# A change to a kernel

A Trainium2 kernel in raw Bass. Each change is traced through the code before it is run; then its result is given, and at the end why.

## The inputs

From the reference program:

~~~python
kernel_name = 'mk_adj_resnorm_d1_adj_r2_cad4e9'
_drawn_inputs = setup_inputs
def setup_inputs(seed: int=0):
    np.random.seed(seed)
    _w = jnp.asarray
    def _rec_inputs():
        import jax
        import jax.numpy as jnp
        _gk = jax.random.key(seed)
        x = -0.0002928 + 1 * jax.random.normal(jax.random.fold_in(_gk, 1), (4096, 256), jnp.float32)
        _a = jax.random.bernoulli(jax.random.fold_in(_gk, 2), 0.000488281, (4096, 4096))
        _af = _a.astype(jnp.float32)
        adj = _af
        return (x, adj)
    x, adj = _rec_inputs()
    def _L0_gnn_setup():
        import jax, jax.numpy as jnp
        import numpy as np
        SIZE_U = 2048
        SIZE_V = 2048
        N = SIZE_U + SIZE_V
        C_IN = 256
        C_OUT = 256
        EDGE_P = 0.005
        LEAKY_SLOPE = 0.01
        def _xavier_uniform(key, shape):
            fan_in, fan_out = shape
            lim = float(np.sqrt(6.0 / (fan_in + fan_out)))
            return jax.random.uniform(key, shape, jnp.float32, minval=-lim, maxval=lim)
        key = jax.random.key(seed)
        k1, k2, k3, k4 = jax.random.split(key, 4)
        x = jax.random.normal(k1, (N, C_IN), jnp.float32)
        adj = (jax.random.uniform(k2, (N, N)) < EDGE_P).astype(jnp.float32)
        weightr = _xavier_uniform(k3, (C_IN, C_OUT))
        weightd = _xavier_uniform(k4, (C_IN, C_OUT))
        bias = jnp.zeros((C_OUT,), jnp.float32)
        return {'x': x, 'adj': adj, 'weightr': weightr, 'weightd': weightd, 'bias': bias}
    _L0_gnn_all = _L0_gnn_setup()
    _L0_gnn_in = {k: v for k, v in _L0_gnn_all.items() if k in ('weightr', 'weightd', 'bias')}
    del _L0_gnn_all
    return {'x': x, 'adj': adj, 'L0_gnn_weightr': _L0_gnn_in['weightr'], 'L0_gnn_weightd': _L0_gnn_in['weightd'], 'L0_gnn_bias': _L0_gnn_in['bias']}
def setup_inputs(seed=0):
    import zlib
    import numpy as np
    out = dict(_drawn_inputs(seed))
    spreads = {'L0_gnn_bias': (0.0, 0.1)}
    factors = {}
    for name, (base, spread) in spreads.items():
        noise = np.random.default_rng([zlib.crc32(name.encode()), seed]).standard_normal(out[name].shape)
        drawn = base * np.exp(spread * noise) if base else spread * noise
        out[name] = jnp.asarray(drawn.astype(out[name].dtype))
    for name, factor in factors.items():
        out[name] = (out[name] * factor).astype(out[name].dtype)
    return out
~~~

## The kernel

This version passes the check below. Parts that the changes do not touch are left out, as marked.

~~~python
import concourse.bass as bass
from concourse import mybir
from contextlib import ExitStack
N = 4096
C = 256
P = 128
TILES = N // P
HALF = TILES // 2
KC = C // P
GROUP = 4
GROUPS = TILES // GROUP
SLOPE = 0.01
EPS = 1e-5
WIDTHS = (1280, 1408, 1408)
NS = len(WIDTHS)
STARTS = tuple(sum(WIDTHS[:s]) for s in range(NS))
K = 8
KS = K + 1
PAY = K + 2
ROW = N + NS * K
BATCH = 4
BATCHES = TILES // BATCH
BP = BATCH * NS
RAW = 3
CAP = 4
LIST_LAG = 6
TABLE_LAG = 3
RING = 24
S_RING = 20
DIAGS = 12
Y_BUFS = 8
AFTER = 3
Z_PAIRS = 8
U_AHEAD = 2
S_AHEAD = 12
def make_plan():
    lists_at = [BATCH * (R // BATCH) + LIST_LAG for R in range(TILES)]
    table_at = [(STARTS[s] + WIDTHS[s]) // P + TABLE_LAG - 1 for s in range(NS)]
    todo = {R: [0, 1] for R in range(0, TILES, 2)}
    order, visits = [], []
    for t in range(TILES):
        now, seen = [], []
        for R, left in todo.items():
            near = [s for s in left if t >= max(table_at[s], lists_at[R])]
            if near == [0] and lists_at[R] >= table_at[1]:
                near = []
            if near and len(now) + 2 * len(near) <= CAP:
                now += [(R + v, s) for v in range(2) for s in near]
                seen += [(R + v, tuple(near)) for v in range(2)]
                todo[R] = [s for s in left if s not in near]
        order.append(now)
        visits.append(seen)
    full = [R + v for R, left in todo.items() if left for v in range(2)]
    rest = [R for R in range(TILES) if R not in full]
    ends = rest + full
    first = [(R, s) for R in full for s in todo[R // 2 * 2]]
    late = [(R, NS - 1) for R in rest] + first + [(R, NS - 1) for R in full]
    lasts = {R: (*todo[R // 2 * 2], NS - 1) for R in ends}
    return order, late, visits, ends, lasts
def sparse_path(nc, ctx, x, adj, wr, wd, bias, out, flag):
    f32 = mybir.dt.float32
    f16 = mybir.dt.float16
    bf16 = mybir.dt.bfloat16
    u32 = mybir.dt.uint32
    ALU = mybir.AluOpType
    ACT = mybir.ActivationFunctionType
    AX = mybir.AxisListType
    def sb(name, shape, dt=f32):
        return ctx.enter_context(nc.sbuf_tensor("s_" + name, shape, dt))
    def sem(name):
        return ctx.enter_context(nc.semaphore("s_" + name))
    GATHERS, LATE, VISITS, ENDS, LASTS = make_plan()
    N_EARLY = sum(map(len, VISITS))
    def visits_of(t):
        return VISITS[t] if 0 <= t < TILES else []
    stage_segs = [visit for now in VISITS for visit in now] + [(R, LASTS[R]) for R in ENDS]
    earlier = [max((m for m in range(k) if stage_segs[m][0] == R), default=-1) for k, (R, _) in enumerate(stage_segs)]
    stage_of = {(R, s): k for k, (R, segs) in enumerate(stage_segs) for s in segs}
    ringed = [g for now in GATHERS + [LATE] for g in now]
    place = {g: n for n, g in enumerate(ringed)}
    built = [(R, s) for R, segs in stage_segs for s in segs]
    built_at = {g: n for n, g in enumerate(built)}
    firsts = [k for k, m in enumerate(earlier) if m < 0]
    first_no = {k: n for n, k in enumerate(firsts)}
    EARLY_DIAGS = sum(k < N_EARLY for k in firsts)
    stages_at = [0]
    for now in VISITS:
        stages_at.append(stages_at[-1] + len(now))
    built_upto = [max(built_at[R, s] for s in segs) + 1 for R, segs in stage_segs]
    tables = [nc.dram_tensor(f"rows{s}", [WIDTHS[s] + 1, C], f32, kind="Internal").ap() for s in range(NS)]
    raw = sb("raw", [P, RAW, ROW])
# ... lines 92 to 101 left out
    before = sb("before", [P, P], f16)
    minus_next = sb("minus_next", [P, P], f16)
    lane_cells = sb("lane_cells", [P, P, BP], f16)
    lanes32 = sb("lanes32", [P, P])
    slots = sb("slots", [P, KS])
    own_lane = sb("own_lane", [P, 1])
    half_neg = sb("half_neg", [P, 8])
    zeros = sb("zeros", [1, C])
    widths = sb("widths", [P, BATCH, NS])
    found = sb("found", [P, 2, BATCH, NS, K], u32)
    valid = sb("valid", [P, BP, K], f16)
    pay = sb("pay", [P, BP, PAY + 1], f16)
    steps = sb("steps", [P, BP, PAY + 1], f16)
    reach = sb("reach", [P, P, BP], f16)
    mask = sb("mask", [P, BP, KS])
    kk = sb("kk", [P, BP])
    count = sb("count", [P, TILES * NS], f16)
    start = sb("start", [P, TILES * NS], f16)
    lane_row = sb("lane_row", [P, TILES * NS])
    lane_idx = sb("lane_idx", [P, TILES * NS], u32)
    sums = sb("sums", [P, TILES])
    parts = sb("parts", [P, NS + 1])
    deg = sb("deg", [P, TILES])
    dinv = sb("dinv", [P, TILES])
    checks = sb("checks", [P, TILES * NS])
    marks = sb("marks", [P, 4])
    stats = sb("stats", [P, Z_PAIRS, 24])
    root = sb("root", [P, TILES])
    diag = sb("diag", [P, DIAGS, P])
    assert ENDS == list(range(TILES))
    xT_bank, h_even, h_odd, list_bank, *y_banks = [
        ctx.enter_context(nc.psum_tensor(f"s_bank{k}", [P, 512], f32)) for k in range(8)]
    h_banks = (h_even, h_odd)
    starts_ps = list_bank[:, 0:BP]
    steps_cols = list_bank[:, 64:64 + BP * (PAY + 1)]
    lane_cols = list_bank[:, 256:256 + BP * (PAY + 1)].rearrange("p (b k) -> p b k", k=PAY + 1)
    raw_ld = [[sem(f"raw_ld{b}{s}") for s in range(NS)] for b in range(RAW)]
    x_ld = [sem(f"x_ld{g}") for g in range(BATCHES)]
    w_ld = [sem(f"w_ld{k}") for k in range(2)]
    bias_ld, zero_st = sem("bias_ld"), sem("zero_st")
    row_st = [sem(f"row_st{t}") for t in range(TILES // 2)]
    consts = sem("consts")
    sum_ok, find_ok = sem("sum_ok"), sem("find_ok")
    parts_ok, two_ok, end_diag = sem("parts_ok"), sem("two_ok"), sem("end_diag")
    deg_ok, pow_ok = sem("deg_ok"), sem("pow_ok")
    xT_ps, xT_ok, h_ps, g_ok = sem("xT_ps"), sem("xT_ok"), sem("h_ps"), sem("g_ok")
    count_ok, start_ps, pay_ok, steps_ps = sem("count_ok"), sem("start_ps"), sem("pay_ok"), sem("steps_ps")
    reach_ok, steps_ok, lane_ps, lane_ok = sem("reach_ok"), sem("steps_ok"), sem("lane_ps"), sem("lane_ok")
    ring_ld = [sem(f"ring_ld{k}") for k in range(RING)]
    spread_ok, y_ps, acc_ok, u_ok = sem("spread_ok"), sem("y_ps"), sem("acc_ok"), sem("u_ok")
    root_ok, diag_ok = sem("root_ok"), sem("diag_ok")
    var_ok, rstd_ok, shift_ok, y_ok = sem("var_ok"), sem("rstd_ok"), sem("shift_ok"), sem("y_ok")
    stored = [sem(f"stored{k}") for k in range(Z_PAIRS)]
    link, bad_ok, bad_ps, flag_ok = sem("link"), sem("bad_ok"), sem("bad_ps"), sem("flag_ok")
    N_CONSTS = 14
    PAIRS = TILES // 2
    GROUPS_END = [(2 * q, 2 * q + 1) for q in range(TILES // 4 - 1)] + [(TILES // 2 - 2,), (TILES // 2 - 1,)]
    group_of = {k: q for q, ks in enumerate(GROUPS_END) for k in ks}
    def y_pair(k):
        return y_banks[(N_EARLY + 2 * k) % Y_BUFS // 2][:, :]
    def y_ps_of(k):
        return y_banks[k % Y_BUFS // 2][:, k % 2 * C:(k % 2 + 1) * C]
    def stat(k, n, m=1):
        return stats[:, k % Z_PAIRS, n:n + m]
    def stat_group(q, n, m):
        ks = GROUPS_END[q]
        first = ks[0] % Z_PAIRS
        return stats[:, first:first + len(ks), n:n + m]
    def z_pair(k, v=0, m=2):
        first = (2 * (k % Z_PAIRS) + v) * C
        return raw[:, 1, first:first + m * C]
    def seg_cols(t, s, more=0):
        first = STARTS[s] + s * K
        return raw[:, t % RAW, first:first + WIDTHS[s] + more]
    def rows_of(R, s):
        n = place[R, s]
        return ring[:, n % RING, :], ring_ld[n % RING], 16 * (n // RING + 1)
    def cells_of(j):
        return slice(j * BP, (j + 1) * BP)
    def table_rows(t):
        s = max(s for s in range(NS) if STARTS[s] <= t * P)
        return tables[s][t * P - STARTS[s]:(t + 1) * P - STARTS[s], :]
    with nc.Block(no_gpsimd_drain=True) as block:
        @block.sync
        def _(sp):
            x_v = x.rearrange("(t p) n -> p t n", p=P)
            def load_x(g):
                sp.dma_start(x_all[:, g * BATCH:(g + 1) * BATCH, :], x_v[:, g * BATCH:(g + 1) * BATCH, :]).then_inc(x_ld[g], 16)
            def load_w(s, w):
                sp.dma_start(weights[:, s], w.rearrange("(k p) n -> p k n", p=P)).then_inc(w_ld[s], 16)
            load_x(0)
            for t in range(TILES):
                if t >= RAW:
                    sp.wait_ge(sum_ok, t - RAW + 1)
                    sp.wait_ge(find_ok, t - RAW + 1)
                for s in range(NS):
                    sp.dma_start(seg_cols(t, s), adj[t * P:(t + 1) * P, STARTS[s]:STARTS[s] + WIDTHS[s]]).then_inc(
                        raw_ld[t % RAW][s], 16)
                if t == 0:
                    load_w(0, wr)
                if t == 2:
                    load_w(1, wd)
                    sp.wait_ge(consts, N_CONSTS)
                    for s in range(NS):
                        sp.dma_start(tables[s][WIDTHS[s]:WIDTHS[s] + 1, :], zeros[:, :]).then_inc(zero_st, 16)
                    sp.dma_start(bias_rows[:, :], bias.partition_broadcast(P)).then_inc(bias_ld, 16)
                g = t // BATCH + 1
                if t % BATCH == 0 and g < BATCHES:
                    load_x(g)
            out_v = out.rearrange("(m v p) n -> m p v n", v=2, p=P)
            for k in range(TILES // 2):
                sp.wait_ge(y_ok, k + 1)
                sp.dma_start(out_v[ENDS[2 * k] // 2],
                             z_pair(k).rearrange("p (v n) -> p v n", v=2)).then_inc(stored[k % Z_PAIRS], 16)
            for k in range(Z_PAIRS):
                sp.wait_ge(stored[k], 16 * PAIRS // Z_PAIRS)
        @block.scalar
        def _(act):
            def turn_out(m):
                act.wait_ge(xT_ps, m + 1)
                if m >= 2:
                    act.wait_ge(h_ps, m - 1)
                nc.scalar.copy(x_cols[:, m % 2].rearrange("p k r -> p (k r)"), xT_bank[:, :]).then_inc(xT_ok, 1)
            def scale_rows(m):
                act.wait_ge(pow_ok, m + 1)
                act.wait_ge(h_ps, m + 1)
                for v in range(2):
                    t = 2 * m + v
                    nc.scalar.activation(acc[:, t, :], h_banks[m % 2][:, v * C:(v + 1) * C], ACT.Copy,
                                         scale=dinv[:, t:t + 1]).then_inc(g_ok, 1)
            def store_rows(m):
                act.wait_ge(g_ok, 2 * m + 2)
                for t in (2 * m, 2 * m + 1):
                    act.dma_start(table_rows(t), acc[:, t, :]).then_inc(row_st[m], 16)
            def make_diag(k):
                n = first_no[k]
                R = stage_segs[k][0]
                act.wait_ge(root_ok, R // 2 + 1)
                if n >= DIAGS:
                    act.wait_ge(y_ps, firsts[n - DIAGS] + 1)
                nc.scalar.activation(diag[:, n % DIAGS, :], ident[:, :], ACT.Copy,
                                     scale=root[:, R:R + 1]).then_inc(diag_ok, 1)
            turn_out(0)
            stage = 0
            for t in range(TILES + AFTER):
                if t == TILES - 1:
                    act.wait_ge(sum_ok, t)
                    for s in range(NS):
                        act.wait_ge(raw_ld[t % RAW][s], 16 * (t // RAW + 1))
                        first = STARTS[s] + s * K
                        i = nc.scalar.activation(junk[:, first:first + WIDTHS[s] + K], seg_cols(t, s, K), ACT.Abs,
                                                 accum_out=parts[:, s:s + 1]).then_inc(parts_ok, 1)
                    act.wait_ge(parts_ok, NS)
                elif t < TILES:
                    for s in range(NS):
                        act.wait_ge(raw_ld[t % RAW][s], 16 * (t // RAW + 1))
                    if t >= 1:
                        act.wait_ge(sum_ok, t)
                    nc.scalar.activation(junk[:, :], raw[:, t % RAW, :], ACT.Abs,
                                         accum_out=sums[:, t:t + 1]).then_inc(sum_ok, 1)
                m = t // 2
                if t % 2 == 0 and 1 <= m <= TILES // 2:
                    scale_rows(m - 1)
                if t % 2 == 1 and m + 1 < TILES // 2:
                    turn_out(m + 1)
                if t % 2 == 0 and 1 <= m <= TILES // 2:
                    store_rows(m - 1)
                if t < TILES:
                    for k in range(stages_at[t], stages_at[t + 1]):
                        if k in first_no:
                            make_diag(k)
                for R, _ in visits_of(t - 3):
                    act.wait_ge(y_ps, stage // 2 * 2 + 2)
                    act.wait_ge(row_st[R // 2], 32)
                    nc.scalar.copy(acc[:, R, :], y_ps_of(stage)).then_inc(acc_ok, 1)
                    stage += 1
            act.wait_ge(find_ok, TILES)
            def sums_out(k):
                act.wait_ge(y_ps, N_EARLY + 2 * k + 2)
                if k >= Z_PAIRS:
                    act.wait_ge(stored[k % Z_PAIRS], 16 * (k // Z_PAIRS))
                nc.scalar.copy(z_pair(k), y_pair(k)).then_inc(u_ok, 1)
            def normal(k):
                act.wait_ge(shift_ok, group_of[k] + 1)
                for v in range(2):
                    i = nc.scalar.activation(z_pair(k, v, 1), z_pair(k, v, 1),
                                             ACT.Identity, bias=stat(k, 20 + v), scale=stat(k, 18 + v))
                i.then_inc(y_ok, 1)
            turned = 0
            for k in range(PAIRS):
                sums_out(k)
                for _ in range(2):
                    if GROUPS_END[group_of[turned]][-1] <= k - U_AHEAD:
                        normal(turned)
                        turned += 1
            for k in range(turned, PAIRS):
                normal(k)
        @block.tensor
        def _(pe):
            def turn_x(m):
                g = 2 * m // BATCH
                pe.wait_ge(x_ld[g], 16)
                if m >= 1:
                    pe.wait_ge(xT_ok, m)
                for v in range(2):
                    for k in range(KC):
                        i = nc.tensor.transpose(xT_bank[:, (v * KC + k) * P:(v * KC + k + 1) * P],
                                                x_all[:, 2 * m + v, k * P:(k + 1) * P], ident[:, :])
                i.then_inc(xT_ps, 1)
            def make_rows(m):
                side = m // (HALF // 2)
                pe.wait_ge(w_ld[side], 16)
                pe.wait_ge(xT_ok, m + 1)
                if m >= 2:
                    pe.wait_ge(g_ok, 2 * m - 2)
                for v in range(2):
                    for k in range(KC):
                        i = nc.tensor.matmul(h_banks[m % 2][:, v * C:(v + 1) * C], x_cols[:, m % 2, v * KC + k, :],
                                             weights[:, side, k, :], start=(k == 0), stop=(k == KC - 1))
                i.then_inc(h_ps, 1)
            def starts_batch(j):
                pe.wait_ge(count_ok, j + 1)
                if j >= 1:
                    pe.wait_ge(lane_ok, j)
                nc.tensor.matmul(starts_ps, before[:, :], count[:, cells_of(j)],
                                 start=True, stop=True).then_inc(start_ps, 1)
            def steps_batch(j):
                pe.wait_ge(pay_ok, j + 1)
                nc.tensor.matmul(steps_cols, minus_next[:, :], pay[:, :, :].rearrange("p b k -> p (b k)"),
                                 start=True, stop=True).then_inc(steps_ps, 1)
            def lanes_batch(j):
                pe.wait_ge(reach_ok, j + 1)
                pe.wait_ge(steps_ok, j + 1)
                for b in range(BP):
                    i = nc.tensor.matmul(lane_cols[:, b, :], reach[:, :, b], steps[:, b, :], start=True, stop=True)
                i.then_inc(lane_ps, 1)
            def add_rows(k):
                R, segs = stage_segs[k]
                if k >= Y_BUFS and k % 2 == 0:
                    if k - Y_BUFS < N_EARLY:
                        pe.wait_ge(acc_ok, k - Y_BUFS + 2)
# ... lines 343 to 389 left out
        def _(pool):
            nc.gpsimd.memset(ident[:, :], 0.0).then_inc(consts, 1)
            nc.gpsimd.memset(before[:, :], 1.0).then_inc(consts, 1)
            nc.gpsimd.memset(minus_next[:, :], 0.0).then_inc(consts, 1)
            for s in range(NS):
                first = STARTS[s] + s * K + WIDTHS[s]
                i = nc.gpsimd.memset(raw[:, :, first:first + K], 1.0)
            i.then_inc(consts, 1)
            nc.gpsimd.iota(lanes32[:, :], [[1, P]], base=0, channel_multiplier=0,
                           allow_small_or_imprecise_dtypes=True).then_inc(consts, 1)
            nc.gpsimd.iota(slots[:, :], [[1, KS]], base=0, channel_multiplier=0,
                           allow_small_or_imprecise_dtypes=True).then_inc(consts, 1)
            nc.gpsimd.iota(own_lane[:, :], [[0, 1]], base=0, channel_multiplier=1,
                           allow_small_or_imprecise_dtypes=True).then_inc(consts, 1)
            nc.gpsimd.memset(zeros[:, :], 0.0).then_inc(consts, 1)
            nc.gpsimd.memset(half_neg[:, :], -0.5).then_inc(consts, 1)
            pool.wait_ge(consts, 9)
            nc.gpsimd.affine_select(out=ident[:, :], in_=ident[:, :], compare_op=ALU.not_equal, fill=1.0, base=0,
                                    pattern=[[-1, P]], channel_multiplier=1).then_inc(consts, 1)
            nc.gpsimd.affine_select(out=before[:, :], in_=before[:, :], compare_op=ALU.is_gt, fill=0.0, base=0,
                                    pattern=[[1, P]], channel_multiplier=-1).then_inc(consts, 1)
            nc.gpsimd.affine_select(out=minus_next[:, :], in_=minus_next[:, :], compare_op=ALU.not_equal, fill=1.0,
                                    base=0, pattern=[[-1, P]], channel_multiplier=1).then_inc(consts, 1)
            pool.wait_ge(consts, 12)
            nc.gpsimd.affine_select(out=minus_next[:, :], in_=minus_next[:, :], compare_op=ALU.not_equal, fill=-1.0,
                                    base=1, pattern=[[-1, P]], channel_multiplier=1).then_inc(consts, 1)
            nc.gpsimd.iota(lane_cells[:, :, :], [[1, P], [0, BP]], base=0, channel_multiplier=0,
                           allow_small_or_imprecise_dtypes=True).then_inc(consts, 1)
            lists_seen = 0
            tables_seen = 0
            def gather(R, s):
                nonlocal lists_seen, tables_seen
                if R // BATCH + 1 > lists_seen:
                    lists_seen = R // BATCH + 1
                    pool.wait_ge(lane_ok, lists_seen)
                if tables_seen == 0:
                    pool.wait_ge(zero_st, 16 * NS)
                pairs = (STARTS[s] + WIDTHS[s] + P) // (2 * P)
                for m in range(tables_seen, pairs):
                    pool.wait_ge(row_st[m], 32)
                tables_seen = max(tables_seen, pairs)
                rows, landed, _ = rows_of(R, s)
                if place[R, s] >= RING:
                    pool.wait_ge(y_ps, stage_of[ringed[place[R, s] - RING]] + 1)
                nc.gpsimd.indirect_dma_start(
                    rows, None, tables[s],
                    bass.IndirectOffsetOnAxis(ap=lane_idx[:, R * NS + s:R * NS + s + 1], axis=0)).then_inc(landed, 16)
            def degrees(m):
                both = slice(2 * m, 2 * m + 2)
                if m < PAIRS - 1:
                    pool.wait_ge(sum_ok, 2 * m + 2)
                    nc.gpsimd.tensor_scalar(deg[:, both], sums[:, both], 1.0 - NS * K, None, ALU.add).then_inc(deg_ok, 1)
                else:
                    pool.wait_ge(sum_ok, 2 * m + 1)
                    nc.gpsimd.tensor_scalar(deg[:, 2 * m:2 * m + 1], sums[:, 2 * m:2 * m + 1], 1.0 - NS * K, None, ALU.add)
                    pool.wait_ge(parts_ok, NS - 1)
                    nc.gpsimd.tensor_tensor(parts[:, NS:NS + 1], parts[:, 0:1], parts[:, 1:2], ALU.add).then_inc(two_ok, 1)
                    pool.wait_ge(two_ok, 1)
                    pool.wait_ge(parts_ok, NS)
                    nc.gpsimd.tensor_scalar(deg[:, 2 * m + 1:2 * m + 2], parts[:, NS - 1:NS], parts[:, NS:NS + 1],
                                            1.0 - NS * K, ALU.add, ALU.add).then_inc(deg_ok, 1)
                pool.wait_ge(deg_ok, m + 1)
                nc.gpsimd.tensor_tensor(dinv[:, both], deg[:, both], half_neg[:, 0:2], ALU.pow).then_inc(pow_ok, 1)
            def roots(m):
                both = slice(2 * m, 2 * m + 2)
                pool.wait_ge(pow_ok, m + 1)
                nc.gpsimd.tensor_tensor(root[:, both], deg[:, both], dinv[:, both], ALU.mult).then_inc(root_ok, 1)
            for t in range(TILES):
                if t % 2 == 1:
                    degrees(t // 2)
                for R, s in GATHERS[t]:
                    gather(R, s)
                if t % 2 == 1 and t < TILES - 1:
                    roots(t // 2)
            def finish(q):
                m = len(GROUPS_END[q])
                pool.wait_ge(var_ok, q + 1)
                nc.gpsimd.tensor_tensor(stat_group(q, 18, 2), stat_group(q, 16, 2),
                                        half_neg[:, 0:2 * m].rearrange("p (k v) -> p k v", v=2),
                                        ALU.pow).then_inc(rstd_ok, 1)
            ended = 0
            end_at = {R: max(n for n, g in enumerate(LATE) if g[0] == R) for R in ENDS}
            for n, (R, s) in enumerate(LATE):
                gather(R, s)
                if n == 1:
                    roots(PAIRS - 1)
                while ended < len(GROUPS_END) and end_at[ENDS[2 * GROUPS_END[ended][-1] + 1]] <= n - 10:
                    finish(ended)
                    ended += 1
            while ended < len(GROUPS_END):
                finish(ended)
                ended += 1
        @block.vector
        def _(dve):
            links = [0]
            def then(i):
                links[0] += 1
                i.then_inc(link, 1)
                dve.wait_ge(link, links[0])
            nc.vector.memset(ones[:, :], 1.0)
            for s in range(NS):
                nc.vector.memset(widths[:, :, s], float(WIDTHS[s]))
                i = nc.vector.memset(pay[:, s::NS, K:K + 1], float(WIDTHS[s]))
            then(i)
            dve.wait_ge(consts, N_CONSTS)
            then(nc.vector.tensor_scalar(pay[:, :, K + 2], own_lane[:, :].broadcast_to([P, BP]), 1.0, None, ALU.mult))
            def find(t, s):
                dve.wait_ge(raw_ld[t % RAW][s], 16 * (t // RAW + 1))
                return nc.vector.max_index(found[:, t // BATCH % 2, t % BATCH, s, :], ones[:, 0:K], seg_cols(t, s, K))
            def count_batch(j):
                if j >= 1:
                    dve.wait_ge(steps_ps, j)
                    dve.wait_ge(start_ps, j)
                cells = found[:, j % 2].rearrange("p b s k -> p (b s) k")
                limit = widths[:, :, :].rearrange("p b s -> p (b s)").unsqueeze(2).broadcast_to([P, BP, K])
                nc.vector.tensor_tensor(valid[:, :, :], cells, limit, ALU.is_lt)
                then(nc.vector.tensor_tensor(pay[:, :, 0:K], cells, limit, ALU.min))
                with nc.allow_low_precision("counts up to 8"):
                    nc.vector.tensor_reduce(count[:, cells_of(j)], valid[:, :, :], AX.X, ALU.add).then_inc(count_ok, 1)
            def starts_of(j):
                dve.wait_ge(start_ps, j + 1)
                then(nc.vector.tensor_copy(start[:, cells_of(j)], starts_ps))
                nc.vector.tensor_scalar(pay[:, :, K + 1], start[:, cells_of(j)], -1.0, None, ALU.mult).then_inc(pay_ok, 1)
            def reach_of(j):
                if j >= 1:
                    dve.wait_ge(lane_ps, j)
                nc.vector.tensor_tensor(reach[:, :, :], lane_cells[:, :, :],
                                        start[:, cells_of(j)].unsqueeze(1).broadcast_to([P, P, BP]),
                                        ALU.is_ge).then_inc(reach_ok, 1)
            def steps_of(j):
                dve.wait_ge(steps_ps, j + 1)
                nc.vector.tensor_copy(steps[:, :, :].rearrange("p b k -> p (b k)"), steps_cols).then_inc(steps_ok, 1)
            def lanes_of(j):
                dve.wait_ge(lane_ps, j + 1)
                nc.vector.tensor_copy(lane_row[:, cells_of(j)], lane_cols[:, :, K + 2])
                then(nc.vector.tensor_scalar(kk[:, :], lane_cols[:, :, K + 1], own_lane[:, :], float(K),
                                             ALU.add, ALU.min))
                then(nc.vector.tensor_tensor(mask[:, :, :], slots[:, :].unsqueeze(1).broadcast_to([P, BP, KS]),
                                             kk[:, :].unsqueeze(2).broadcast_to([P, BP, KS]), ALU.is_equal))
                then(nc.vector.tensor_tensor(mask[:, :, :], mask[:, :, :], lane_cols[:, :, 0:KS], ALU.mult))
                with nc.allow_low_precision("whole numbers up to 1408"):
                    nc.vector.tensor_reduce(lane_idx[:, cells_of(j)], mask[:, :, :], AX.X, ALU.add).then_inc(lane_ok, 1)
            n_built = 0
            def build(k):
                nonlocal n_built
                R, segs = stage_segs[k]
                dve.wait_ge(lane_ok, R // BATCH + 1)
                for s in segs:
                    if n_built >= S_RING:
                        dve.wait_ge(y_ps, stage_of[built[n_built - S_RING]] + 1)
                    nc.vector.tensor_scalar(spread[:, n_built % S_RING, :], lanes32[:, :],
                                            lane_row[:, R * NS + s:R * NS + s + 1], None,
                                            ALU.is_equal).then_inc(spread_ok, 1)
                    n_built += 1
            stage = 0
            for t in range(TILES + 1):
                j = t // BATCH - 1
                for s in range(NS):
                    if t < TILES:
                        i = find(t, s)
                        if s == NS - 1:
                            i.then_inc(find_ok, 1)
                    if t % BATCH == 0 and 0 <= j < BATCHES and s == 0:
                        starts_of(j)
                        reach_of(j)
                    if t % BATCH == 0 and 0 <= j < BATCHES and s == 1:
                        steps_of(j)
                    if t % BATCH == 1 and 0 <= j < BATCHES and s == 1:
                        lanes_of(j)
                for _ in visits_of(t - 1):
# ... lines 560 to 565 left out
            with nc.allow_low_precision("counts"):
                then(nc.vector.tensor_reduce(checks[:, 0:TILES], count[:, :].rearrange("p (t s) -> p t s", s=NS), AX.X,
                                             ALU.add))
            dve.wait_ge(deg_ok, PAIRS)
            then(nc.vector.scalar_tensor_tensor(checks[:, 0:TILES], checks[:, 0:TILES], 1.0, deg[:, :],
                                                ALU.add, ALU.is_equal))
            then(nc.vector.tensor_reduce(marks[:, 0:1], checks[:, 0:TILES], AX.X, ALU.min))
            lanes_of(BATCHES - 1)
            then(nc.vector.tensor_tensor(checks[:, :], start[:, :], count[:, :], ALU.add))
            then(nc.vector.tensor_reduce(marks[:, 1:2], checks[:, :], AX.X, ALU.max))
            then(nc.vector.tensor_scalar(marks[:, 1:2], marks[:, 1:2], float(P), None, ALU.is_gt))
            then(nc.vector.tensor_scalar(marks[:, 0:1], marks[:, 0:1], 1.0, None, ALU.is_lt))
            dve.wait_ge(lane_ok, BATCHES)
            nc.vector.tensor_tensor(marks[:, 2:3], marks[:, 0:1], marks[:, 1:2], ALU.max).then_inc(bad_ok, 1)
            for k in range(S_AHEAD):
                build(N_EARLY + k)
            dve.wait_ge(root_ok, PAIRS)
            for g in range(BATCHES):
                dve.wait_ge(x_ld[g], 16)
            for k in firsts[EARLY_DIAGS:]:
                n, R = first_no[k], stage_segs[k][0]
                dve.wait_ge(y_ps, firsts[n - DIAGS] + 1)
                nc.vector.tensor_scalar(diag[:, n % DIAGS, :], ident[:, :], root[:, R:R + 1], None,
                                        ALU.mult).then_inc(end_diag, 1)
            def ending(k):
                zk = z_pair(k)
                dve.wait_ge(u_ok, k + 1)
                then(nc.vector.scalar_tensor_tensor(zk, zk, SLOPE, zk, ALU.mult, ALU.max))
                for v in range(2):
                    R = ENDS[2 * k + v]
                    i = nc.vector.scalar_tensor_tensor(z_pair(k, v, 1), x_all[:, R, :], root[:, R:R + 1],
                                                       z_pair(k, v, 1), ALU.mult, ALU.add)
                then(i)
                for v in range(2):
                    i = nc.vector.bn_stats(stat(k, 6 * v, 6), z_pair(k, v, 1))
                then(i)
                if k and k == GROUPS_END[group_of[k]][0]:
                    shift(group_of[k] - 1)
                for v in range(2):
                    i = nc.vector.bn_aggr(stat(k, 12 + 2 * v, 2), stat(k, 6 * v, 6))
                then(i)
            def means(q, which):
                return stat_group(q, 12, 4).rearrange("p k (v t) -> p k v t", t=2)[:, :, :, which]
            def shift(q):
                dve.wait_ge(rstd_ok, q + 1)
                nc.vector.scalar_tensor_tensor(stat_group(q, 20, 2), means(q, 0), -1.0, stat_group(q, 18, 2),
                                               ALU.mult, ALU.mult).then_inc(shift_ok, 1)
            for k in range(PAIRS):
                for v in range(2):
                    if 2 * k + S_AHEAD + v < TILES:
                        build(N_EARLY + 2 * k + S_AHEAD + v)
                ending(k)
                q = group_of[k]
                if k == GROUPS_END[q][-1]:
                    first, m = GROUPS_END[q][0], len(GROUPS_END[q])
                    nc.vector.scalar_tensor_tensor(
                        stat_group(q, 16, 2),
                        deg[:, 2 * first:2 * (first + m)].rearrange("p (k v) -> p k v", v=2), EPS, means(q, 1),
                        ALU.mult, ALU.add).then_inc(var_ok, 1)
            shift(len(GROUPS_END) - 1)
            dve.wait_ge(bad_ps, 1)
            nc.vector.tensor_scalar(flag[:, :], list_bank[:, 0:1], 0.0, None, ALU.is_gt).then_inc(flag_ok, 1)
def dense_path(nc, ctx, x, adj, wr, wd, bias, out):
    f32 = mybir.dt.float32
    ALU = mybir.AluOpType
    ACT = mybir.ActivationFunctionType
    AX = mybir.AxisListType
    def sb(name, shape):
        return ctx.enter_context(nc.sbuf_tensor("g_" + name, shape, f32))
    def pb(name, shape):
        return ctx.enter_context(nc.psum_tensor("g_" + name, shape, f32))
    def sem(name):
        return ctx.enter_context(nc.semaphore("g_" + name))
    adj_rows = [sb(f"adj_rows{u}", [P, N]) for u in range(2)]
    x_rows = [sb(f"x_rows{u}", [P, C]) for u in range(2)]
    x_cols = [sb(f"x_cols{u}", [P, KC * P]) for u in range(2)]
    adj_cols = [sb(f"adj_cols{u}", [P, GROUP * P]) for u in range(2)]
    weights = sb("weights", [P, 2, KC, C])
    feats = sb("feats", [P, TILES, C])
    bias_rows = sb("bias_rows", [P, C])
    ident = sb("ident", [P, P])
    deg = sb("deg", [P, 4])
# ... lines 648 to 673 left out
    LINKS_A = 3
    LINKS_B = 6
    with nc.Block() as block:
        @block.sync
        def _(sp):
            for s, w in enumerate((wr, wd)):
                sp.dma_start(weights[:, s], w.rearrange("(k p) n -> p k n", p=P)).then_inc(const_ld, 16)
            sp.dma_start(bias_rows[:, :], bias.partition_broadcast(P)).then_inc(const_ld, 16)
            def load(rows, ld):
                for u, r in enumerate(rows):
                    sp.dma_start(x_rows[u][:, :], x[bass.ds(r * P, P), :]).then_inc(ld[u], 16)
                    sp.dma_start(adj_rows[u][:, :], adj[bass.ds(r * P, P), :]).then_inc(ld[u], 16)
            load((0, 1), a_ld)
            with sp.Fori(1, TILES // 2) as pair:
                i = pair * 2
                sp.wait_ge(a_feat, i)
                load((i, i + 1), a_ld)
            sp.wait_ge(a_feat, TILES)
            load((0, 1), b_ld)
            with sp.Fori(1, TILES // 2) as pair:
                i = pair * 2
                sp.wait_ge(b_read, i)
                load((i, i + 1), b_ld)
        @block.scalar
        def _(act):
            with act.Fori(0, TILES // 2) as pair:
                i = pair * 2
                for u in range(2):
                    act.wait_ge(a_xT_ps, i + u + 1)
                    nc.scalar.copy(x_cols[u][:, :], cols_ps[u][:, 0:KC * P]).then_inc(a_xT, 1)
            with act.Fori(0, TILES // 2) as pair:
                i = pair * 2
                for u in range(2):
                    for g in range(GROUPS):
                        act.wait_ge(b_T_ps, (i + u) * GROUPS + g + 1)
                        nc.scalar.copy(adj_cols[g % 2][:, :], cols_ps[g % 2][:, :]).then_inc(b_T, 1)
        @block.tensor
        def _(pe):
            pe.wait_ge(ident_ok, 3)
            pe.wait_ge(const_ld, 48)
            for s in range(2):
                with pe.Fori(s * HALF // 2, (s + 1) * HALF // 2) as pair:
                    i = pair * 2
                    for u in range(2):
                        pe.wait_ge(a_ld[u], i * 16 + 32)
                        for k in range(KC):
                            t = nc.tensor.transpose(cols_ps[u][:, k * P:(k + 1) * P],
                                                    x_rows[u][:, k * P:(k + 1) * P], ident[:, :])
                        t.then_inc(a_xT_ps, 1)
                        pe.wait_ge(a_xT, i + u + 1)
                        for k in range(KC):
                            m = nc.tensor.matmul(prod_ps[u][:, :], x_cols[u][:, k * P:(k + 1) * P],
                                                 weights[:, s, k, :], start=(k == 0), stop=(k == KC - 1))
                        m.then_inc(a_prod, 1)
            pe.wait_ge(a_feat, TILES)
            def transposes(u, g):
                for j in range(GROUP):
                    c = g * GROUP + j
                    t = nc.tensor.transpose(cols_ps[g % 2][:, j * P:(j + 1) * P],
                                            adj_rows[u][:, c * P:(c + 1) * P], ident[:, :])
                t.then_inc(b_T_ps, 1)
            with pe.Fori(0, TILES // 2) as pair:
                i = pair * 2
                for u in range(2):
                    pe.wait_ge(b_ld[u], i * 16 + 32)
                    transposes(u, 0)
                    for g in range(GROUPS):
                        if g + 1 < GROUPS:
                            transposes(u, g + 1)
                        pe.wait_ge(b_T, (i + u) * GROUPS + g + 1)
                        for j in range(GROUP):
                            c = g * GROUP + j
                            m = nc.tensor.matmul(prod_ps[u][:, :], adj_cols[g % 2][:, j * P:(j + 1) * P],
                                                 feats[:, c, :], start=(c == 0), stop=(c == TILES - 1))
                    m.then_inc(b_prod, 1)
        @block.gpsimd
        def _(pool):
            nc.gpsimd.memset(minus_half[:, :], -0.5).then_inc(ident_ok, 1)
            nc.gpsimd.memset(ident[:, :], 0.0).then_inc(ident_ok, 1)
            pool.wait_ge(ident_ok, 2)
            nc.gpsimd.affine_select(out=ident[:, :], in_=ident[:, :], compare_op=ALU.not_equal, fill=1.0, base=0,
                                    pattern=[[-1, P]], channel_multiplier=1).then_inc(ident_ok, 1)
            with pool.Fori(0, TILES // 2) as pair:
                i = pair * 2
                for u in range(2):
                    pool.wait_ge(a_deg, i + u + 1)
                    nc.gpsimd.tensor_tensor(deg[:, 2:3], deg[:, 1:2], minus_half[:, :], ALU.pow).then_inc(a_pow, 1)
            with pool.Fori(0, TILES // 2) as pair:
                i = pair * 2
                for u in range(2):
                    pool.wait_ge(b_var, i + u + 1)
                    nc.gpsimd.tensor_tensor(stats[:, 13:14], stats[:, 12:13], minus_half[:, :],
                                            ALU.pow).then_inc(b_rstd, 1)
                    pool.wait_ge(b_y, i + u + 1)
                    pool.dma_start(out[bass.ds((i + u) * P, P), :], y[u][:, :]).then_inc(b_st[u], 16)
                for u in range(2):
                    pool.wait_ge(b_st[u], i * 8 + 16)
        @block.vector
        def _(dve):
            with dve.Fori(0, TILES // 2) as pair:
                i = pair * 2
                for u in range(2):
                    t = i + u
                    links = [t * LINKS_A]
                    def link(ins):
                        ins.then_inc(dve_step, 1)
                        links[0] = links[0] + 1
                        dve.wait_ge(dve_step, links[0])
                    dve.wait_ge(a_ld[u], i * 16 + 32)
                    link(nc.vector.reduce_sum(deg[:, 0:1], adj_rows[u][:, :], axis=AX.X))
                    nc.vector.tensor_scalar(deg[:, 1:2], deg[:, 0:1], 1.0, 1e-38, ALU.add, ALU.max).then_inc(a_deg, 1)
                    link(nc.vector.tensor_scalar(deg[:, 3:4], deg[:, 0:1], 1.0, 0.0, ALU.add, ALU.is_gt))
                    dve.wait_ge(a_pow, t + 1)
                    link(nc.vector.tensor_tensor(dinv[:, bass.ds(t, 1)], deg[:, 2:3], deg[:, 3:4], ALU.mult))
                    dve.wait_ge(a_prod, t + 1)
                    nc.vector.tensor_scalar(feats[:, bass.ds(t, 1), :], prod_ps[u][:, :], dinv[:, bass.ds(t, 1)],
                                            None, ALU.mult).then_inc(a_feat, 1)
            dve.wait_ge(const_ld, 48)
            with dve.Fori(0, TILES // 2) as pair:
                i = pair * 2
                for u in range(2):
                    t = i + u
                    links = [t * LINKS_B + TILES * LINKS_A]
                    def link(ins):
                        ins.then_inc(dve_step, 1)
                        links[0] = links[0] + 1
                        dve.wait_ge(dve_step, links[0])
                    dve.wait_ge(b_prod, t + 1)
                    link(nc.vector.tensor_tensor(z[:, 0, :], prod_ps[u][:, :], feats[:, bass.ds(t, 1), :], ALU.add))
                    link(nc.vector.scalar_tensor_tensor(z[:, 1, :], z[:, 0, :], dinv[:, bass.ds(t, 1)],
                                                        bias_rows[:, :], ALU.mult, ALU.add))
                    link(nc.vector.scalar_tensor_tensor(z[:, 2, :], z[:, 1, :], SLOPE, z[:, 1, :], ALU.mult, ALU.max))
                    dve.wait_ge(b_ld[u], i * 16 + 32)
                    nc.vector.tensor_tensor(z[:, 3, :], z[:, 2, :], x_rows[u][:, :], ALU.add).then_inc(b_read, 1)
                    dve.wait_ge(b_read, t + 1)
                    link(nc.vector.bn_stats(stats[:, 0:6], z[:, 3, :]))
                    nc.vector.tensor_tensor(stats[:, 6:8], stats[:, 1:3], stats[:, 4:6], ALU.add)
                    link(nc.vector.tensor_tensor(stats[:, 8:9], stats[:, 1:2], stats[:, 4:5], ALU.subtract))
                    nc.vector.tensor_scalar(stats[:, 9:10], stats[:, 6:7], 0.5, None, ALU.mult)
                    nc.vector.tensor_scalar(stats[:, 11:12], stats[:, 7:8], 1.0 / C, EPS, ALU.mult, ALU.add)
                    link(nc.vector.tensor_tensor(stats[:, 10:11], stats[:, 8:9], stats[:, 8:9], ALU.mult))
                    nc.vector.scalar_tensor_tensor(stats[:, 12:13], stats[:, 10:11], 0.25, stats[:, 11:12],
                                                   ALU.mult, ALU.add).then_inc(b_var, 1)
                    dve.wait_ge(b_rstd, t + 1)
                    nc.vector.tensor_scalar(y[u][:, :], z[:, 3, :], stats[:, 9:10], stats[:, 13:14],
                                            ALU.subtract, ALU.mult).then_inc(b_y, 1)
def program(nc, x, adj, wr, wd, bias, out):
    with ExitStack() as ctx:
        flag = ctx.enter_context(nc.sbuf_tensor("flag", [P, 1], mybir.dt.int32))
        with ExitStack() as inner:
            sparse_path(nc, inner, x, adj, wr, wd, bias, out, flag)
        again = nc.values_load(flag[0:1, 0:1], min_val=0, max_val=1)
        with nc.If(again != 0):
            dense_path(nc, ctx, x, adj, wr, wd, bias, out)
_INS = ['x', 'adj', 'L0_gnn_weightr', 'L0_gnn_weightd', 'L0_gnn_bias']
def kernel(**inputs):
# ... lines 830 to 835 left out
    for name in _INS:
        a = _np.ascontiguousarray(inputs[name])
        arrays[f"in_{name}_dram"] = a
        args.append(nc.dram_tensor(f"in_{name}_dram", a.shape, _mybir.dt.from_np(a.dtype), kind="ExternalInput").ap())
    args.append(nc.dram_tensor("out_0_dram", (N, C), _mybir.dt.float32, kind="ExternalOutput").ap())
# ... lines 841 to 844 left out
~~~

## The check

Each version is built for the chip and then run in the instruction-level simulator with its race detector on. The run must end, and the outputs must be finite and agree with the reference within bounds. A version can fail by a data race, a semaphore race, a deadlock, NaN or inf, wrong values, a read of memory that it has not written, or a refusal by the build. The simulator fills memory that was never written with NaN and refuses most reads of bytes that still belong to an earlier tile.

## Change 1, to the kernel above

~~~diff
--- before.py
+++ after.py
@@ -464,9 +464,7 @@
             def finish(q):
                 m = len(GROUPS_END[q])
                 pool.wait_ge(var_ok, q + 1)
-                nc.gpsimd.tensor_tensor(stat_group(q, 18, 2), stat_group(q, 16, 2),
-                                        half_neg[:, 0:2 * m].rearrange("p (k v) -> p k v", v=2),
-                                        ALU.pow).then_inc(rstd_ok, 1)
+                nc.gpsimd.tensor_scalar(stat_group(q, 18, 2), stat_group(q, 16, 2), -0.5, None, ALU.pow).then_inc(rstd_ok, 1)
             ended = 0
             end_at = {R: max(n for n, g in enumerate(LATE) if g[0] == R) for R in ENDS}
             for n, (R, s) in enumerate(LATE):
~~~

### Trace

1. The diff has one hunk, inside `finish(q)` on the GpSimd queue. The `tensor_tensor` call with inputs `stat_group(q, 16, 2)` and `half_neg[:, 0:2 * m]` becomes `tensor_scalar` with input `stat_group(q, 16, 2)`, scalar `-0.5`, second scalar `None` and op `ALU.pow`. Output `stat_group(q, 18, 2)` and the increment of `rstd_ok` stay. The buffers touched are `stats` and, as a dropped read, `half_neg`. The line `m = len(GROUPS_END[q])` becomes unused.

2. Shapes. `PAIRS` is 16. `GROUPS_END` holds (0,1), (2,3), up to (12,13) for q = 0 to 6, then (14,) and (15,), so there are 9 groups.
 - q = 0: `first` is 0 and the slice is `stats[:, 0:2, 18:20]`, shape [128, 2, 2]. The input is `stats[:, 0:2, 16:18]`, the same shape.
 - q = 4: ks = (8, 9), first = 8 % 8 = 0, the same slots as q = 0.
 - q = 7: ks = (14,), first = 6, shape [128, 1, 2].
 - q = 8: ks = (15,), first = 7, so 7:8 stays inside `Z_PAIRS` = 8.
 
 Input and output match in each case, and dim 0 is the 128 partitions. Columns 16:18 and 18:20 are disjoint, so nothing is overwritten while it is read.

3. Does the scalar form compute the same thing? `half_neg` was filled by `nc.gpsimd.memset(half_neg[:, :], -0.5)`, so each old exponent was -0.5. For operand order, the vector queue has `tensor_scalar(..., start, -1.0, None, ALU.mult)` and `tensor_scalar(..., marks[:, 1:2], float(P), None, ALU.is_gt)`. The second is ordered: the tensor is the left operand and the scalar the right. The pow is therefore variance to the power -0.5, as before, not -0.5 to the power variance. Values agree to rounding.

4. Can the base be zero or negative, giving NaN or inf? Columns 16:18 come from `deg * EPS + means(q, 1)`. `means(q, 1)` picks columns 13 and 15, the variances from `bn_aggr`. `deg` is at least 1 on this path, because adjacency entries are 0 or 1 and `1.0 - NS * K` removes the 24 marker ones. The base is at least 1e-5, so the result is finite.

5. Waits. `pool.wait_ge(var_ok, q + 1)` remains, and `var_ok` is incremented by the vector instruction that writes columns 16:18, once per group. At q = 0 the wait is for 1, at q = 4 for 5, at q = 8 for 9. The new instruction still carries `.then_inc(rstd_ok, 1)`, and `shift(q)` waits `rstd_ok` for q + 1. The final values match: 9 increments, and `shift(8)` waits for 9. No wait left with the removed lines.

6. Slot reuse. Does the output at q = 4 overwrite slots that q = 0 still serves? `normal(0)` and `normal(1)` on ScalarE read columns 18 to 21 of slots 0 and 1. `finish(4)` needs `var_ok` 5, after `ending(9)`. That waits `u_ok` 10, and `sums_out(9)` waits `stored[1]` for 16; `ending(8)` likewise follows `stored[0]`. Those stores wait for `y_ok`, which follows `normal`. The order is closed by `act.wait_ge(stored[k % Z_PAIRS], ...)`.

7. Neighbours on GpSimd. Before `finish(q)` come gathers and `roots(PAIRS - 1)`; none writes `stats`. `half_neg` is still needed by `degrees`, which reads `half_neg[:, 0:2]`, so the memset and the `consts` total of 14 stay unchanged. A shorter or longer instruction here shifts timing only, since consumers wait on `rstd_ok`.

8. Is the instruction legal on its engine? Both operands are fp32 in SBUF, so the bar on PSUM does not apply. `stats` uses the default f32 of `sb`. `nc.gpsimd.tensor_scalar` with an immediate and `None` already appears in `degrees` with `ALU.add`, on a slice of two columns. `ALU.pow` on GpSimd already appears in `degrees`. The combination of pow with `tensor_scalar` on GpSimd is new to this kernel, and the care taken in both paths to keep an exponent tile (`half_neg`, `minus_half`) raises a doubt. The Trainium skill does not say whether this pairing is accepted, so this stays an open risk, with no printed line that shows a refusal. The three-dimensional pattern is no new form for the engine: the old call took the same `stat_group` views.

9. The left-out body of `add_rows` and the left-out parts of `kernel` touch no operand of the changed instruction as far as the printed names show; nothing is inferred from them.

10. Weighing. Values, ordering, shapes and semaphore counts all carry over. The riskiest new access is the scalar pow reading columns 16:18, ordered by `pool.wait_ge(var_ok, q + 1)`. The remaining risk is a build refusal of the pow and `tensor_scalar` pairing on GpSimd. The forecast is a pass.

Verdict before the run: it passes the check (chance of passing: 70 in 100).

### Result

The version was refused by the build.

~~~text
AssertionError: tensor_scalar on nc.gpsimd: op0=pow and op1=bypass must each be one of bypass, add, subtract, mult, max, min, is_equal, is_gt, is_ge, is_le, is_lt, the Pool engine's TENSOR_SCALAR op set (neuron-cc: NCC_IXCG966 "Instruction engine check failed (Pool)"; a bit-vector op pair is a Vector-engine-only form there, NCC_IBIR766). not_equal and the bit-vector ops run on nc.vector.tensor_scalar; divide, pow, mod and abs_max on neither engine's tensor_scalar
  line 822, in program: sparse_path(nc, inner, x, adj, wr, wd, bias, out, flag)
  line 389, in sparse_path: @block.gpsimd
  line 475, in _: finish(ended)
  line 467, in finish: nc.gpsimd.tensor_scalar(stat_group(q, 18, 2), stat_group(q, 16, 2), -0.5, None, ALU.pow).then_inc(rstd_ok, 1)
~~~

## Why change 1 failed

Another version passed the same check. Against the failing version (the hunks that bear on the fault; 4 others are left out):

~~~diff
--- before.py
+++ after.py
@@ -150,7 +149,7 @@
     ring_ld = [sem(f"ring_ld{k}") for k in range(RING)]
     spread_ok, y_ps, acc_ok, u_ok = sem("spread_ok"), sem("y_ps"), sem("acc_ok"), sem("u_ok")
     root_ok, diag_ok = sem("root_ok"), sem("diag_ok")
-    var_ok, rstd_ok, shift_ok, y_ok = sem("var_ok"), sem("rstd_ok"), sem("shift_ok"), sem("y_ok")
+    var_ok, sd_ok, shift_ok, y_ok = sem("var_ok"), sem("sd_ok"), sem("shift_ok"), sem("y_ok")
     stored = [sem(f"stored{k}") for k in range(Z_PAIRS)]
     link, bad_ok, bad_ps, flag_ok = sem("link"), sem("bad_ok"), sem("bad_ps"), sem("flag_ok")
     N_CONSTS = 14
@@ -287,14 +286,24 @@
                     i = nc.scalar.activation(z_pair(k, v, 1), z_pair(k, v, 1),
                                              ACT.Identity, bias=stat(k, 20 + v), scale=stat(k, 18 + v))
                 i.then_inc(y_ok, 1)
+            def deviations(q):
+                act.wait_ge(var_ok, q + 1)
+                nc.scalar.activation(stat_group(q, 18, 2), stat_group(q, 16, 2), ACT.Sqrt).then_inc(sd_ok, 1)
             turned = 0
+            rooted = 0
             for k in range(PAIRS):
                 sums_out(k)
+                if rooted < len(GROUPS_END) and GROUPS_END[rooted][-1] <= k - 1:
+                    deviations(rooted)
+                    rooted += 1
                 for _ in range(2):
                     if GROUPS_END[group_of[turned]][-1] <= k - U_AHEAD:
                         normal(turned)
                         turned += 1
             for k in range(turned, PAIRS):
+                while rooted <= group_of[k]:
+                    deviations(rooted)
+                    rooted += 1
                 normal(k)
         @block.tensor
         def _(pe):
@@ -455,28 +464,18 @@
                 pool.wait_ge(pow_ok, m + 1)
                 nc.gpsimd.tensor_tensor(root[:, both], deg[:, both], dinv[:, both], ALU.mult).then_inc(root_ok, 1)
             for t in range(TILES):
+                if t == TILES - 1:
+                    gather(*GATHERS[t][0])
                 if t % 2 == 1:
                     degrees(t // 2)
-                for R, s in GATHERS[t]:
+                for R, s in GATHERS[t][t == TILES - 1:]:
                     gather(R, s)
                 if t % 2 == 1 and t < TILES - 1:
                     roots(t // 2)
-            def finish(q):
-                m = len(GROUPS_END[q])
-                pool.wait_ge(var_ok, q + 1)
-                nc.gpsimd.tensor_scalar(stat_group(q, 18, 2), stat_group(q, 16, 2), -0.5, None, ALU.pow).then_inc(rstd_ok, 1)
-            ended = 0
-            end_at = {R: max(n for n, g in enumerate(LATE) if g[0] == R) for R in ENDS}
             for n, (R, s) in enumerate(LATE):
                 gather(R, s)
                 if n == 1:
                     roots(PAIRS - 1)
-                while ended < len(GROUPS_END) and end_at[ENDS[2 * GROUPS_END[ended][-1] + 1]] <= n - 10:
-                    finish(ended)
-                    ended += 1
-            while ended < len(GROUPS_END):
-                finish(ended)
-                ended += 1
         @block.vector
         def _(dve):
             links = [0]
@@ -605,7 +604,12 @@
             def means(q, which):
                 return stat_group(q, 12, 4).rearrange("p k (v t) -> p k v t", t=2)[:, :, :, which]
             def shift(q):
-                dve.wait_ge(rstd_ok, q + 1)
+                rstd, low = stat_group(q, 18, 2), stat_group(q, 22, 2)
+                dve.wait_ge(sd_ok, q + 1)
+                then(nc.vector.reciprocal(rstd, rstd))
+                then(nc.vector.scalar_tensor_tensor(low, stat_group(q, 16, 2), -0.5, rstd, ALU.mult, ALU.mult))
+                then(nc.vector.tensor_tensor(low, low, rstd, ALU.mult))
+                then(nc.vector.scalar_tensor_tensor(rstd, low, 1.5, rstd, ALU.add, ALU.mult))
                 nc.vector.scalar_tensor_tensor(stat_group(q, 20, 2), means(q, 0), -1.0, stat_group(q, 18, 2),
                                                ALU.mult, ALU.mult).then_inc(shift_ok, 1)
             for k in range(PAIRS):
~~~

The Pool form of `tensor_scalar` accepts only the operations in the message's list, and `pow` is not among them. The changed call in `finish` passes `-0.5, None, ALU.pow`. The builder reads this as `op0=pow` and `op1=bypass`, and the assertion fires on `op0`, since bypass is in the list. It fires at the first traced call, `finish(ended)` with `ended` at 0, inside the loop over `LATE`. Shapes, waits and values play no part.

The rule comes from the message, which adds that pow runs "on neither engine's tensor_scalar". The printed skill pages give no Pool operation list.

What protected the passing kernel was the instruction form: `nc.gpsimd.tensor_tensor` with `half_neg` as a tensor of exponents, as `degrees` still does for `dinv`.

The other version deletes `finish`. ScalarE computes `ACT.Sqrt` in `deviations`, signalled by `sd_ok`, and `shift` applies `nc.vector.reciprocal` and one Newton step, `r * (1.5 - 0.5 * v * r * r)`. That removes the refused instruction, so it is a cure and does not merely silence the check.

On a chip. The build refuses this version, so no program exists and nothing reaches a chip.

The trace in hindsight. Step 8 failed. It found the exact pairing, "The combination of pow with `tensor_scalar` on GpSimd is new to this kernel", and even read `half_neg` and `minus_half` as a warning. It then left the doubt as "an open risk", and step 10 forecast a pass. The two precedents it quoted did not join up: `degrees` uses `tensor_scalar` only with `ALU.add`, and `ALU.pow` only under `tensor_tensor`. Acceptance of an operation in one form was allowed to weigh for the other.

The printed code leaned the other way. Both paths fill a constant exponent tile and use `tensor_tensor` for every power, four sites before the change (two in each path), where an immediate would have been shorter. That is strong evidence but no proof; the builder's list settles it.

The remaining steps hold on recount: nine groups, matching shapes, `var_ok` and the old `rstd_ok` each reaching 9, and slot reuse guarded by `stored`. They concern a program that was never built. No second fault was named.

To carry over. When a change moves an ALU operation from `tensor_tensor` to `tensor_scalar` on the Pool engine, check that operation against that instruction's own set: `ALU.pow` is accepted in the first form here and refused in the second. A constant tile kept only to feed such an operation is a sign that the immediate form may be barred.
